# Reordering of the value, score, sum and prefetch stages across the batches of a hand-scheduled cross-attention kernel

A Trainium2 kernel in Tile, reviewed for correctness before it was run.

## The reference

~~~python
import numpy as np
import jax
import jax.numpy as jnp
def _softmax(x, axis=-1):
    return jax.nn.softmax(x, axis=axis)
def _gelu(x):
    return jax.nn.gelu(x, approximate=True)
def _silu(x):
    return jax.nn.silu(x)
def _sigmoid(x):
    return jax.nn.sigmoid(x)
def _layernorm(x, axis=-1, eps=1e-05):
    m = jnp.mean(x, axis=axis, keepdims=True)
    v = jnp.var(x, axis=axis, keepdims=True)
    return (x - m) / jnp.sqrt(v + eps)
def _scatter_add(tgt, idx, src, axis=0):
    return tgt.at[idx].add(src)
def _segment_sum(src, seg, n):
    return jax.ops.segment_sum(src, seg, n)
kernel_name = 'mk_xattn_seq_d1_seqx_r2_d3dc25'
def setup_inputs(seed: int=0):
    np.random.seed(seed)
    _w = jnp.asarray
    def _rec_inputs():
        import jax
        import jax.numpy as jnp
        _rk = jax.random.key(seed)
        x = -0.0003929 + 0.9999 * jax.random.normal(jax.random.fold_in(_rk, 1), (8, 512, 1024), jnp.float32)
        _lenS = 512 - jax.random.randint(jax.random.fold_in(_rk, 7), (8,), 0, max(1, 512 // 4) + 1, jnp.int32)
        _lenS2 = 512 - jax.random.randint(jax.random.fold_in(_rk, 8), (8,), 0, max(1, 512 // 4) + 1, jnp.int32)
        _ctx_2048P = jax.random.normal(jax.random.fold_in(_rk, 11), (8, 16, 1024), jnp.float32)
        _ctx_2048c = jax.random.dirichlet(jax.random.fold_in(_rk, 511), 0.3 * jnp.ones((16,), jnp.float32), (8, 512))
        _ctx_2048t = jnp.einsum('bsk,bkd->bsd', _ctx_2048c, _ctx_2048P)
        _ctx_2048t = _ctx_2048t * jax.lax.rsqrt(jnp.mean(jnp.square(_ctx_2048t)) + 1e-12) * 0.953939
        ctx_2048 = 2.81802e-05 + 1.00001 * (_ctx_2048t + 0.3 * jax.random.normal(jax.random.fold_in(_rk, 611), (8, 512, 1024), jnp.float32))
        return (x, ctx_2048)
    x, ctx_2048 = _rec_inputs()
    def _L0_xattn_setup():
        import jax, jax.numpy as jnp
        import numpy as np
        B, C1, C2, N = (8, 512, 512, 1024)
        D = C2 // 8
        key = jax.random.key(seed)
        ks = jax.random.split(key, 8)
        s1 = 1.0 / np.sqrt(C1)
        s2 = 1.0 / np.sqrt(C2)
        return {'x1': jax.random.normal(ks[0], (B, C1, N), jnp.float32), 'x2': jax.random.normal(ks[1], (B, C2, N), jnp.float32), 'Wq': jax.random.uniform(ks[2], (D, C1), jnp.float32, -s1, s1), 'bq': jax.random.uniform(ks[3], (D,), jnp.float32, -s1, s1), 'Wk': jax.random.uniform(ks[4], (D, C2), jnp.float32, -s2, s2), 'bk': jax.random.uniform(ks[5], (D,), jnp.float32, -s2, s2), 'Wv': jax.random.uniform(ks[6], (C1, C2), jnp.float32, -s2, s2), 'bv': jax.random.uniform(ks[7], (C1,), jnp.float32, -s2, s2)}
    _L0_xattn_all = _L0_xattn_setup()
    _L0_xattn_in = {k: v for k, v in _L0_xattn_all.items() if k in ('Wq', 'bq', 'Wk', 'bk', 'Wv', 'bv')}
    del _L0_xattn_all
    return {'x': x, 'ctx_2048': ctx_2048, 'L0_xattn_Wq': _L0_xattn_in['Wq'], 'L0_xattn_bq': _L0_xattn_in['bq'], 'L0_xattn_Wk': _L0_xattn_in['Wk'], 'L0_xattn_bk': _L0_xattn_in['bk'], 'L0_xattn_Wv': _L0_xattn_in['Wv'], 'L0_xattn_bv': _L0_xattn_in['bv']}
def reference(x, ctx_2048, L0_xattn_Wq, L0_xattn_bq, L0_xattn_Wk, L0_xattn_bk, L0_xattn_Wv, L0_xattn_bv):
    import jax
    import jax.numpy as jnp
    def _L0_xattn_ref(x1, x2, Wq, bq, Wk, bk, Wv, bv):
        import jax, jax.numpy as jnp
        import numpy as np
        B, C1, C2, N = (8, 512, 512, 1024)
        D = C2 // 8
        q = jnp.einsum('bcn,dc->bnd', x1, Wq) + bq
        k = jnp.einsum('bcn,dc->bdn', x2, Wk) + bk[:, None]
        v = jnp.einsum('bcn,dc->bdn', x2, Wv) + bv[:, None]
        attn = jax.nn.softmax(jnp.einsum('bnd,bdm->bnm', q, k), axis=2)
        attn_out = jnp.einsum('bcm,bnm->bcn', v, attn)
        return attn_out + x1
    x = _L0_xattn_ref(x, ctx_2048, L0_xattn_Wq, L0_xattn_bq, L0_xattn_Wk, L0_xattn_bk, L0_xattn_Wv, L0_xattn_bv)
    return x
_drawn_inputs = setup_inputs
def setup_inputs(seed=0):
    import zlib
    import numpy as np
    out = dict(_drawn_inputs(seed))
    spreads = {}
    factors = {'L0_xattn_bq': 2.746, 'L0_xattn_bk': 8.0}
    for name, (base, spread) in spreads.items():
        noise = np.random.default_rng([zlib.crc32(name.encode()), seed]).standard_normal(out[name].shape)
        drawn = base * np.exp(spread * noise) if base else spread * noise
        out[name] = jnp.asarray(drawn.astype(out[name].dtype))
    for name, factor in factors.items():
        out[name] = (out[name] * factor).astype(out[name].dtype)
    return out
~~~

## The kernel before

This version deadlocked:

~~~text
DeadlockException: Deadlock detected!
Tile ps_s_0_3_0_440 (needed by I-441, InstMatmult from kernel.py::85) is waiting for a slot of tag 'sc' of pool 'ps_s' (bufs=1); all of that tag's slots are held by ps_s_0_2_1_409.
Tile es_0_1_406 (needed by I-407, InstTensorCopy from kernel.py::122) is waiting for a slot of tag 'es' of pool 'sb' (bufs=1); all of that tag's slots are held by es_0_0_337.
If the tiles on a line above must be live at the same time, raise bufs= for their tag or give some of them another tag.
  line 394, in kernel: with _tile.TileContext(nc) as tc:
~~~

~~~python
from contextlib import ExitStack
import concourse.bass as bass
import concourse.tile as tile
from concourse import mybir
from concourse.bass import ts
from concourse.bass_isa import ReduceOp
from concourse._compat import with_exitstack
F32 = mybir.dt.float32
FR = mybir.dt.float32r
AF = mybir.ActivationFunctionType
ALU = mybir.AluOpType
AX = mybir.AxisListType
T = 4096.0
SPLIT = 1.0 - 2.0**-13
@with_exitstack
def kernel_body(
    ctx: ExitStack,
    tc: tile.TileContext,
    x1: bass.AP,
    x1T: bass.AP,
    x2: bass.AP,
    wqk: bass.AP,
    bqk: bass.AP,
    wvT: bass.AP,
    bv: bass.AP,
    outT: bass.AP,
):
    nc = tc.nc
    P = 128
    B, C, N = x1.shape
    D = wqk.shape[3]
    CT = C // P
    MT = N // P
    H = 512
    QN = 256
    lo, hi = slice(0, D), slice(D, 2 * D)
    const = ctx.enter_context(tc.tile_pool(name="const", bufs=1))
    sb = ctx.enter_context(tc.tile_pool(name="sb", bufs=1))
    dram = ctx.enter_context(tc.tile_pool(name="dram", bufs=2, space=bass.MemoryType.DRAM))
    ps_a = ctx.enter_context(tc.tile_pool(name="ps_a", bufs=3, space=bass.MemoryType.PSUM))
    ps_s = ctx.enter_context(tc.tile_pool(name="ps_s", bufs=1, space=bass.MemoryType.PSUM))
    wqk_sb = const.tile([P, 2, CT, D], F32, name="wqk_sb")
    bqk_sb = const.tile([P, 2], F32, name="bqk_sb")
    seed = const.tile([P, C], F32, name="bv_seed")
    w = {k: const.tile([P, CT, C], FR, name=f"w{k}") for k in "hld"}
    class Batch:
        def __init__(self, b):
            self.b = b
            self.x, self.c, self.v, self.raw, self.top = {}, {}, {}, {}, {}
            self.e, self.es, self.den, self.r, self.mx = {}, {}, {}, {}, {}
            self.X, self.Y, self.y, self.v4 = {}, {}, {}, {}
            self.xq = lambda h, c: self.x[h][:, c, :]
    def f32(t):
        return t.bitcast(F32)
    def load_x(s, x, *halves):
        for h in halves:
            s.x[h] = sb.tile([P, CT, H], F32, tag="x", name=f"x{s.b}_{x.tensor.name}_{h}", bufs=2)
            nc.sync.dma_start(s.x[h], x[s.b].rearrange("(t p) n -> p t n", p=P)[:, :, ts(h, H)])
    def project(s, which, x):
        ps = ps_s.tile([P, 2, H], F32, tag="sc", name=f"ps_{'qk'[which]}_{s.b}")[:, 0, :]
        for c in range(CT):
            for h, r in ((0, lo), (1, hi)):
                nc.tensor.matmul(
                    ps[r, :], wqk_sb[:, which, c, :], x(h, c), start=(c == 0), stop=(c == CT - 1)
                )
        return ps
    def queries(s):
        ps = project(s, 0, s.xq)
        s.q = sb.tile([P, N], F32, tag="q", name=f"q_{s.b}")
        for h, r in ((0, lo), (1, hi)):
            nc.scalar.activation(s.q[r, ts(h, H)], ps[r, :], AF.Identity, bias=bqk_sb[r, 0:1])
        for h, r, o in ((0, lo, hi), (1, hi, lo)):
            nc.sync.dma_start(s.q[o, ts(h, H)], s.q[r, ts(h, H)])
    def keys(s):
        ps = project(s, 1, lambda h, c: s.x[h][:, c, :])
        s.k = sb.tile([P, H], F32, tag="k", name=f"k_{s.b}")
        nc.scalar.activation(s.k, ps, AF.Identity, bias=bqk_sb[:, 1:2])
    def scores(s, Q, part):
        if part == 0:
            s.raw[Q] = sb.tile([P, MT, QN], F32, tag="raw", name=f"e_{s.b}_{Q}", bufs=3)
        ps = ps_s.tile([P, 2, H], F32, tag="sc", name=f"ps_s_{s.b}_{Q}_{part}")
        for z in range(2):
            i = 2 * part + z
            for g, r in ((0, lo), (1, hi)):
                nc.tensor.matmul(
                    ps[:, g, ts(z, QN)], s.k[r, ts(i, P)], s.q[r, ts(Q, QN)], start=True, stop=True,
                    skip_group_check=True,
                )
        to = s.raw[Q].rearrange("p (g i) n -> p g i n", g=2)[:, :, 2 * part : 2 * part + 2, :]
        nc.scalar.copy(to, ps.rearrange("p g (i n) -> p g i n", i=2))
    def highest(s, Q):
        r = s.raw[Q]
        f = sb.tile([P, 4, QN], F32, tag="fold", name=f"max_{s.b}_{Q}")
        nc.vector.tensor_tensor(f, r[:, 0:4, :], r[:, 4:8, :], ALU.max)
        nc.vector.tensor_tensor(f[:, 0:2, :], f[:, 0:2, :], f[:, 2:4, :], ALU.max)
        nc.vector.tensor_tensor(f[:, 0, :], f[:, 0, :], f[:, 1, :], ALU.max)
        s.top[Q] = sb.tile([P, QN], F32, tag="top", name=f"top_{s.b}_{Q}", bufs=2)
        nc.gpsimd.partition_all_reduce(s.top[Q], f[:, 0, :], P, ReduceOp.max)
    def unit(s, u):
        return s.raw[u // 2][:, :, ts(u % 2, P)]
    def lower(s, u):
        e = unit(s, u)
        top = s.top[u // 2][:, ts(u % 2, P)].unsqueeze(1).to_broadcast([P, MT, P])
        nc.vector.tensor_tensor(e, e, top, ALU.subtract)
    def exponential(s, u):
        e = unit(s, u)
        nc.scalar.activation(e, e, AF.Exp)
    def half_of(k, shape, name):
        return sb.tile(shape, FR, tag=f"k{k}", name=f"k{k}_{name}", bufs=5)
    def high(s, u):
        e = unit(s, u)
        s.e[u] = {"h": half_of("h", [P, MT, P], f"e{s.b}_{u}")}
        nc.scalar.activation(s.e[u]["h"], e, AF.Copy, scale=SPLIT)
    def rests(s, u):
        e, k = unit(s, u), s.e[u]
        k["l"] = half_of("l", [P, MT, P], f"e{s.b}_{u}")
        k["d"] = half_of("d", [P, MT, P], f"e{s.b}_{u}")
        nc.vector.tensor_tensor(k["l"], e, f32(k["h"]), ALU.subtract)
        nc.vector.scalar_tensor_tensor(k["d"], f32(k["l"]), -T, f32(k["h"]), ALU.mult, ALU.add)
    def begin_sum(s, Q):
        s.es[Q] = sb.tile([P, 4, QN], F32, tag="es", name=f"es_{s.b}_{Q}")
        nc.scalar.copy(s.es[Q], s.raw[Q][:, 0:4, :])
        nc.gpsimd.dma_start(s.es[Q], s.raw[Q][:, 4:8, :], accum_op=ALU.add)
    def total(s, Q):
        den = sb.tile([P, 4 * QN], F32, tag="den", name=f"den_{s.b}_{Q}")
        nc.gpsimd.partition_all_reduce(den, s.es[Q].rearrange("p g n -> p (g n)"), P, ReduceOp.add)
        row = dram.tile([1, 4 * QN], F32, tag="row", name=f"row_{s.b}_{Q}")
        nc.sync.dma_start(row, den[0:1, :])
        few = sb.tile([P, 2, 4], F32, tag="few", name=f"few_{s.b}_{Q}", bufs=2)
        with nc.allow_non_contiguous_dma(reason="one row to a column"):
            for t in range(2):
                nc.sync.dma_start(few[:, t, :], row.rearrange("o (g t p) -> t p (o g)", g=4, t=2)[t])
        s.den[Q] = few
    def shares(s, Q):
        r = sb.tile([P, 3, 2], F32, tag="r", name=f"r_{s.b}_{Q}", bufs=2)
        nc.vector.tensor_reduce(r[:, 0, :], s.den[Q], axis=AX.X, op=ALU.add)
        nc.vector.reciprocal(r[:, 0, :], r[:, 0, :])
        nc.vector.tensor_scalar_mul(r[:, 1, :], r[:, 0, :], 1.0 + 1.0 / T)
        nc.vector.tensor_scalar_mul(r[:, 2, :], r[:, 0, :], 1.0 / T)
        s.r[Q] = r
    def chunk(s, k):
        src = s.x[k // 2][:, :, ts(k % 2, QN)]
        p = {z: half_of(z, [P, CT, QN], f"x{s.b}_{k}") for z in "hld"}
        nc.scalar.activation(p["h"], src, AF.Copy, scale=SPLIT)
        s.c[k] = p
        def rest():
            nc.vector.tensor_tensor(p["l"], src, f32(p["h"]), ALU.subtract)
            nc.vector.scalar_tensor_tensor(p["d"], f32(p["l"]), -T, f32(p["h"]), ALU.mult, ALU.add)
        return rest
    def seed_x(s, j):
        s.X[j] = ps_a.tile([P, C], F32, tag="X", name=f"ps_vX_{s.b}_{j}")
        nc.scalar.copy(s.X[j], seed)
    def values(s, j):
        k, cols = s.c[j // 2], ts(j % 2, P)
        s.Y[j] = ps_a.tile([P, C], F32, tag="Y", name=f"ps_vY_{s.b}_{j}")
        for z, ps in (("d", s.Y[j]), ("h", s.X[j]), ("l", s.X[j])):
            for c in range(CT):
                nc.tensor.matmul(
                    ps, k[z][:, c, cols], w[z][:, c, :], start=(z == "d" and c == 0),
                    stop=(z != "h" and c == CT - 1), skip_group_check=True,
                )
    def take_values(s, j):
        s.y[j] = sb.tile([P, C], F32, tag="y", name=f"vy_{s.b}_{j}", bufs=2)
        nc.scalar.copy(s.y[j], s.Y[j])
        if j % 2 == 0:
            s.v4[j // 2] = sb.tile([P, 2, C], F32, tag="v4", name=f"v4_{s.b}_{j // 2}")
        nc.vector.scalar_tensor_tensor(s.v4[j // 2][:, j % 2, :], s.X[j], T + 1.0, s.y[j], ALU.mult, ALU.subtract)
    def high_values(s, p):
        s.v[p] = {z: sb.tile([P, 2, C], FR, tag=f"v{z}{p}", name=f"v{z}_{s.b}_{p}") for z in "hld"}
        nc.scalar.activation(s.v[p]["h"], s.v4[p], AF.Copy, scale=SPLIT / T)
    def rest_values(s, p):
        v = s.v[p]
        nc.vector.scalar_tensor_tensor(v["l"], f32(v["h"]), -T, s.v4[p], ALU.mult, ALU.add)
        nc.vector.tensor_tensor(v["d"], f32(v["h"]), f32(v["l"]), ALU.subtract)
    def results(s, u, hooks=None):
        e = s.e[u]
        X = ps_a.tile([P, C], F32, tag="X", name=f"ps_oX_{s.b}_{u}")
        Y = ps_a.tile([P, C], F32, tag="Y", name=f"ps_oY_{s.b}_{u}")
        for m in range(MT):
            v = s.v[m // 2]
            for z, ps in (("d", Y), ("h", X), ("l", X)):
                nc.tensor.matmul(
                    ps, e[z][:, m, :], v[z][:, m % 2, :], start=(m == 0 and z != "l"),
                    stop=(m == MT - 1 and z != "h"), skip_group_check=True,
                )
            if hooks and m in hooks:
                hooks[m]()
        s.X[u], s.Y[u] = X, Y
    def take_results(s, u):
        r = s.r[u // 2]
        y = sb.tile([P, C], F32, tag="y", name=f"oy_{s.b}_{u}", bufs=2)
        nc.scalar.activation(y, s.Y[u], AF.Identity, scale=r[:, 2, u % 2 : u % 2 + 1])
        o = sb.tile([P, C], F32, tag="o", name=f"o_{s.b}_{u}", bufs=4)
        nc.vector.scalar_tensor_tensor(o, s.X[u], r[:, 1, u % 2 : u % 2 + 1], y, ALU.mult, ALU.subtract)
        nc.gpsimd.dma_start(o, x1T[s.b, ts(u, P), :], accum_op=ALU.add)
        nc.sync.dma_start(outT[s.b, ts(u, P), :], o)
    def split_weights():
        raw = sb.tile([P, CT, C], F32, tag="raw", name="w_raw", bufs=3)
        big = sb.tile([P, CT, C], F32, tag="raw", name="w_big", bufs=3)
        nc.sync.dma_start(raw, wvT)
        yield
        for z in (slice(0, 2), slice(2, 4)):
            nc.scalar.activation(w["h"][:, z], raw[:, z], AF.Copy, scale=SPLIT)
            nc.scalar.mul(big[:, z], raw[:, z], T)
            nc.vector.scalar_tensor_tensor(w["l"][:, z], f32(w["h"][:, z]), -T, big[:, z], ALU.mult, ALU.add)
            nc.vector.tensor_tensor(w["d"][:, z], f32(w["h"][:, z]), f32(w["l"][:, z]), ALU.subtract)
    def head(s):
        nc.scalar.dma_start(wqk_sb, wqk)
        nc.gpsimd.dma_start(bqk_sb, bqk)
        nc.gpsimd.dma_start(seed, bv.broadcast_to([P, C]))
        load_x(s, x2, 0, 1)
        weights = split_weights()
        next(weights)
        x1_sb = {}
        for h in range(2):
            for z in range(2):
                x1_sb[h, z] = t = sb.tile([P, 2, H], F32, tag=f"v{'hl'[z]}{2 + h}", name=f"x1_head_{h}{z}")
                nc.sync.dma_start(
                    t, x1[s.b, 2 * z * P : 2 * (z + 1) * P, ts(h, H)].rearrange("(t p) n -> p t n", p=P)
                )
        warm = const.tile([P, C], F32, name="warm")
        nc.vector.memset(warm, 0.0)
        for i in range(3):
            ps = ps_a.tile([P, C], F32, tag="X", name=f"ps_warm{i}")
            nc.tensor.matmul(ps, warm[:, 0:P], warm, start=True, stop=True)
        nc.scalar.activation(warm[:, 0:1], warm[:, 0:1], AF.Exp)
        rest = chunk(s, 0)
        rest()
        keys(s)
        for _ in weights:
            pass
        nc.scalar.mul(seed, seed, T / (T + 1.0))
        seed_x(s, 0)
        seed_x(s, 1)
        for k in (1, 2, 3):
            chunk(s, k)()
        s.xq = lambda h, c: x1_sb[h, c // 2][:, c % 2, :]
    def soften(s, u):
        lower(s, u)
        exponential(s, u)
    def first_values(s, n):
        for j in range(MT):
            values(s, j)
            if j + 2 < MT:
                seed_x(s, j + 2)
            take_values(s, j)
            if j % 2:
                high_values(s, j // 2)
            if j == 2:
                queries(s)
            if j == 3:
                scores(s, 0, 0)
                scores(s, 0, 1)
                highest(s, 0)
            if j == 4:
                soften(s, 0)
                high(s, 0)
                scores(s, 1, 0)
            if j == 5:
                soften(s, 1)
                high(s, 1)
                rests(s, 0)
                scores(s, 1, 1)
                begin_sum(s, 0)
                load_x(n, x1, 0, 1)
            if j == 6:
                scores(s, 2, 0)
                highest(s, 1)
                rests(s, 1)
            if j == 7:
                soften(s, 2)
                high(s, 2)
                soften(s, 3)
                begin_sum(s, 1)
                scores(s, 2, 1)
                highest(s, 2)
            if j % 2:
                rest_values(s, j // 2)
        total(s, 0)
    def later_values(s, n, p):
        for j in range(MT):
            values(s, j)
            if j in (3, 5):
                scores(s, 2, j // 2 - 1)
            if j == 0:
                take_results(p, MT - 1)
                if n:
                    load_x(n, x1, 0, 1)
                soften(s, 1)
                highest(s, 1)
            else:
                take_values(s, j - 1)
            if j + 2 < MT:
                seed_x(s, j + 2)
            if j in (3, 5, 7):
                high_values(s, j // 2 - 1)
            if j == 1:
                high(s, 0)
                begin_sum(s, 0)
            if j == 2:
                rests(s, 0)
                high(s, 1)
                soften(s, 2)
            if j in (3, 5, 7):
                rest_values(s, j // 2 - 1)
            if j == 4:
                rests(s, 1)
                soften(s, 3)
                high(s, 2)
                total(s, 0)
            if j == 5:
                begin_sum(s, 1)
            if j == 6:
                highest(s, 2)
        take_values(s, MT - 1)
        high_values(s, 3)
        rest_values(s, 3)
    def all_results(s, n):
        for u in range(MT):
            hooks = {0: {1: lambda: scores(s, 3, 0)}, 1: {3: lambda: scores(s, 3, 1)}}.get(u, {})
            if n:
                hooks |= {
                    0: {5: lambda: queries(n)},
                    4: {3: lambda: keys(n)},
                    5: {1: lambda: scores(n, 0, 0), 5: lambda: scores(n, 0, 1)},
                    6: {3: lambda: scores(n, 1, 0)},
                    7: {1: lambda: scores(n, 1, 1)},
                }.get(u, {})
            if u + 4 < MT:
                lower(s, u + 4)
            results(s, u, hooks)
            if n and u == 0:
                load_x(n, x2, 0, 1)
            if u % 2 == 1 and u < 7:
                total(s, u // 2 + 1)
            if u:
                take_results(s, u - 1)
            if 0 < u + 3 < MT:
                high(s, u + 3)
            if u + 4 < MT:
                exponential(s, u + 4)
            if n and u >= 4:
                rest = chunk(n, u - 4)
            if u + 2 < MT:
                rests(s, u + 2)
            if n and u >= 4:
                rest()
            if u == 1:
                highest(s, 3)
            if n and u == 6:
                highest(n, 0)
            if n and u == 7:
                seed_x(n, 0)
                seed_x(n, 1)
                soften(n, 0)
            if u in (1, 3):
                begin_sum(s, u // 2 + 2)
            if u % 2 == 0:
                shares(s, u // 2)
        if not n:
            take_results(s, MT - 1)
    states = [Batch(b) for b in range(B)] + [None]
    with tc.manual_schedule():
        head(states[0])
        for b in range(B):
            s, n = states[b : b + 2]
            if b:
                later_values(s, n, states[b - 1])
            else:
                first_values(s, n)
            all_results(s, n)
_OUT = (8, 1024, 512)
def kernel(x, ctx_2048, L0_xattn_Wq, L0_xattn_bq, L0_xattn_Wk, L0_xattn_bk, L0_xattn_Wv, L0_xattn_bv):
    import numpy as _np
    import concourse.bacc as _bacc
    import concourse.tile as _tile
    from concourse.bass_utils import run_bass_kernel_spmd as _run
    laid = {
        "x1": _np.asarray(x),
        "x1T": _np.asarray(x).transpose(0, 2, 1),
        "x2": _np.asarray(ctx_2048),
        "wqk": _np.stack([_np.asarray(L0_xattn_Wq), _np.asarray(L0_xattn_Wk)]).reshape(2, 64, 4, 128).transpose(3, 0, 2, 1),
        "bqk": _np.stack([_np.asarray(L0_xattn_bq), _np.asarray(L0_xattn_bk)] * 2).reshape(2, 2, 64).transpose(0, 2, 1).reshape(128, 2),
        "wvT": _np.asarray(L0_xattn_Wv).reshape(512, 4, 128).transpose(2, 1, 0),
        "bv": _np.asarray(L0_xattn_bv).reshape(1, 512),
    }
    nc = _bacc.Bacc("TRN2", target_bir_lowering=False, num_devices=1, dynamic_dma_scratch_size=8192)
    arrays, args = {}, []
    for name, a in laid.items():
        a = _np.ascontiguousarray(a)
        arrays[f"in_{name}_dram"] = a
        args.append(nc.dram_tensor(f"in_{name}_dram", a.shape, mybir.dt.from_np(a.dtype), kind="ExternalInput").ap())
    args.append(nc.dram_tensor("out_0_dram", _OUT, F32, kind="ExternalOutput").ap())
    with _tile.TileContext(nc) as tc:
        kernel_body(tc, *args)
    r = _run(nc, [arrays], core_ids=[0])
    return r.results[0]["out_0_dram"].transpose(0, 2, 1)
~~~

## The change

The kernel computes cross-attention for eight batches in a hand-set instruction order, using split float32r products so that three matmuls give close to fp32 accuracy. This version moves several stages so that every single-buffered tile is finished before its successor is first written. `total(s, 0)` precedes the next `begin_sum`, values are split one step earlier, and the last score block moves ahead of the next batch's queries. The next batch's x2 load, the last row maximum and the chunk splits move to match.

~~~diff
--- before.py
+++ after.py
@@ -270,14 +270,14 @@
             if j == 7:
                 soften(s, 2)
                 high(s, 2)
                 soften(s, 3)
+                total(s, 0)
                 begin_sum(s, 1)
                 scores(s, 2, 1)
                 highest(s, 2)
             if j % 2:
                 rest_values(s, j // 2)
-        total(s, 0)
     def later_values(s, n, p):
         for j in range(MT):
             values(s, j)
             if j in (3, 5):
@@ -291,18 +291,18 @@
             else:
                 take_values(s, j - 1)
             if j + 2 < MT:
                 seed_x(s, j + 2)
-            if j in (3, 5, 7):
+            if j in (2, 4, 6):
                 high_values(s, j // 2 - 1)
             if j == 1:
                 high(s, 0)
                 begin_sum(s, 0)
             if j == 2:
                 rests(s, 0)
                 high(s, 1)
                 soften(s, 2)
-            if j in (3, 5, 7):
+            if j in (2, 4, 6):
                 rest_values(s, j // 2 - 1)
             if j == 4:
                 rests(s, 1)
                 soften(s, 3)
@@ -316,21 +316,21 @@
         high_values(s, 3)
         rest_values(s, 3)
     def all_results(s, n):
         for u in range(MT):
-            hooks = {0: {1: lambda: scores(s, 3, 0)}, 1: {3: lambda: scores(s, 3, 1)}}.get(u, {})
+            hooks = {0: {0: lambda: scores(s, 3, 0), 5: lambda: scores(s, 3, 1)}}.get(u, {})
             if n:
                 hooks |= {
-                    0: {5: lambda: queries(n)},
+                    1: {1: lambda: queries(n)},
                     4: {3: lambda: keys(n)},
                     5: {1: lambda: scores(n, 0, 0), 5: lambda: scores(n, 0, 1)},
                     6: {3: lambda: scores(n, 1, 0)},
                     7: {1: lambda: scores(n, 1, 1)},
                 }.get(u, {})
             if u + 4 < MT:
                 lower(s, u + 4)
             results(s, u, hooks)
-            if n and u == 0:
+            if n and u == 1:
                 load_x(n, x2, 0, 1)
             if u % 2 == 1 and u < 7:
                 total(s, u // 2 + 1)
             if u:
@@ -338,15 +338,13 @@
             if 0 < u + 3 < MT:
                 high(s, u + 3)
             if u + 4 < MT:
                 exponential(s, u + 4)
-            if n and u >= 4:
-                rest = chunk(n, u - 4)
             if u + 2 < MT:
                 rests(s, u + 2)
             if n and u >= 4:
-                rest()
-            if u == 1:
+                chunk(n, u - 4)()
+            if u == 0:
                 highest(s, 3)
             if n and u == 6:
                 highest(n, 0)
             if n and u == 7:
~~~

## The check

The check is the build for the chip, then a run in the instruction-level simulator with its race detector on. The run must end, and the outputs must be finite and agree with the reference within bounds. The ways it can end:

A. it passes
B. a data race: two accesses to the same memory (SBUF, PSUM or DRAM) that nothing orders, a PSUM bank conflict among them
C. a semaphore race: a wait that different increments can meet, or an increment or clear that is not ordered with a wait and can change what the wait sees
D. deadlock or hang: instructions wait on each other for ever, whether the build finds the cycle, the simulator stops, or the run times out
E. NaN or inf turns up in an output or on the way
F. wrong values: finite, but they differ from the reference by more than the check allows
G. a read of memory that was never written or still holds another tile's data, or an access out of bounds
H. the build refuses the kernel: no space, an operand or instruction that the hardware rules do not allow, or a check of the builder such as low-precision accumulation
I. the chip stops the program with an error

## The review, before the run

**Slot waits are the main risk**, since the version before stopped there. Each engine issues in code order. If every tile's first write comes after the last access of the tile whose slot it takes, the code order satisfies all waits and no cycle exists. The tags were checked against that rule.

- `es` (1): in `first_values` j=7, `total(s, 0)` now precedes `begin_sum(s, 1)`, so the Pool reduction that frees `es_0` is queued before the DMA that needs `es_1`. Later batches run total 0 at j=4 and sum 1 at j=5. In `all_results`, u=1 runs total 1 then sum 2, u=3 runs total 2 then sum 3, and u=5 runs total 3.
- `v4` (1): `take_values(2)` runs at j=3 in `later_values`. Its predecessor is read by `high_values(0)` and `rest_values(0)`, now at j=2. Pairs 1 and 2 finish at j=4 and j=6, before the first writes at j=5 and j=7. Pair 3 finishes after the loop.
- `q` (1): `scores(s, 3, 1)` runs at u=0, m=5, and `queries(n)` at u=1, m=1, so the old q is dead. `k` is replaced at u=4.
- `x` (2): `queries(n)` reads the x1 tiles at u=1, and `load_x(n, x2, 0, 1)` follows `results` in that trip. Chunks read x2 through u=7, and the next x1 load is at j=0.
- `raw` (3): block 3 is written at u=0, after block 0's last use (`rests(s, 1)` and sum 0). The next batch's block 0 comes at u=5, when blocks 1 and 2 are dead.
- `kh` (5): the tightest points are j=2 (x1–x3, e0, e1) and j=4 (x2, x3, e0–e2). Both need exactly five. `kl` and `kd` need at most four there. At u=4..7 `kh` needs four at most.
- `top` (2), `fold`, `den`, `few`, `r`, `y`, `o`: each is read before its slot is needed. `r[3]` survives to `take_results(p, MT - 1)` at j=0.
- `sc` (1): each matmul group is followed by its ACT read before the next group.
- PSUM X (3): `seed_x(n, 0)` and `seed_x(n, 1)` at u=7 sit beside oX_7, making three. oX_6 was taken earlier in that trip. oX_7 is taken at j=0 before `seed_x(s, 2)`. Y holds at most two.

**Data order.** `highest(s, 3)` at u=0 follows both score hooks and precedes `lower(s, 6)` at u=2. Block 2's maximum precedes `lower(s, 4)`. Each `begin_sum` follows both exponentials of its block. `high`, `rests` and `results` stay in that order for each unit. The `xq` lambda reads `self.x` when `queries(n)` runs, while it still names x1.

**Last batch.** `n` is None, so only the score hooks remain. The final `take_results` uses `r[3]` from u=6.

**Space.** SBUF adds up to about 219,296 bytes per partition. The 224 KiB partition less the 8,192-byte scratch is 221,184, so it fits narrowly. PSUM is 3+3+2 = 8 banks.

**Numerics.** With x = h+l and w = wh+wl/T, (T+1)X − Y = T·x·w. The seed T/(T+1)·bv becomes T·bv. The output scales 1+1/T and 1/T match.

**Written bits.** The Trainium skill's PSUM page says a matmul without the first flag adds to ACT-written data only where the bits are set. `ps_warm0..2` set them on X, and `results` rewrites whole banks with `start=True` afterwards. This holds if the three warm tiles take three different slots.

**Races and reads.** Every buffer is a tracked tile, including the DRAM `row`. Score banks are separate for the two row groups. Projection halves use different quadrants. All of q is written by ACT or DMA before it is read.

**Least trust:** the seeded X banks in `head`, because they rely on slot rotation. That code is unchanged. Next is the turnover of `raw`, `sc` and `q` over u=0 and u=1, which the trace above closes.

A 79%, B 2%, C 1%, D 9%, E 1%, F 4%, G 1%, H 2%, I 1%.

Forecast: A

## The result

The version passed the check.

## Why

**What the earlier run decides.** In code order, the old j=7 trip of `first_values` had `begin_sum(s, 1)`, then `scores(s, 2, 1)` and `highest(s, 2)`; `total(s, 0)` came only after the loop.

The report's numbers fit this. Tile `es_0_1_406` is first written by I-407, the ACT copy in `begin_sum`. The next tile is `ps_s_0_2_1_409`, so the one number between, 408, is the accumulate DMA on the Pool queue.

The holder `es_0_0` was written first, at j=5. Its last reader, the Pool reduction in `total(s, 0)`, stood after the waiter. I-407 waited for that reduction. The reduction stood on Pool behind the DMA, which needs I-407, and behind the reduction in `highest(s, 2)`, which needs an ACT copy queued behind I-407.

The `sc` line follows from this. `ps_s_0_2_1` could not be emptied by the blocked ACT, and PE had gone on to the hook that needed its slot. The reduction's data were complete and `es_0_0` was still held, so Pool evidently kept code order under `tc.manual_schedule()`.

**`es` now.** `total(s, 0)` stands directly before `begin_sum(s, 1)`, so the release precedes the wait on every queue. Putting the two lines the other way round would leave the DMA ahead of the reduction on Pool again and restore the cycle (not run).

**`v4` in later batches.** `take_values(s, 2)` runs at j=3 and first writes pair 1. With the old `if j in (3, 5, 7):`, pair 0 was still to be read by `rest_values`, later on the same engine, DVE. That would block batch 1; the old build never showed it (not run). With `if j in (2, 4, 6):`, pair 0 is complete after `take_values(s, 1)` and fully read at j=2.

**`q` and `sc`.** The old hooks put `queries(n)` at u=0, m=5 and `scores(s, 3, 1)` at u=1, m=3. The ACT write of the new q would have waited for that PE read of the old q. The PE read would have waited for the `sc` slot, which ACT still had to empty: a second cycle by reading (not run). Now `5: lambda: scores(s, 3, 1)` is in u=0 and `1: {1: lambda: queries(n)}` follows.

**`x`.** `queries(n)` reads x1 through `self.x` at u=1, and `load_x(n, x2, 0, 1)` moved to `if n and u == 1:` after `results`. Left at u=0, it would have rebound `self.x` to x2 before the moved query projection, giving queries of the wrong tensor (not run).

**Row maximum.** `highest(s, 3)` at u=0 follows both score hooks and precedes `lower(s, 6)` at u=2.

**Chunk splits.** `chunk(n, u - 4)()` leaves the order on ACT and on DVE as it was, since `rests` issues nothing on ACT.

**Numerics.** With l of the weights scaled by T, (T+1)X − Y = T·x·w. The seed, multiplied by T/(T+1), becomes T·bv. The change does not touch this.

**What stays open.** One passing run does not say which moves were needed beyond `es`. No bounds or errors are shown.

## On a chip

The Trainium skill's PSUM page says that written bits carry over from earlier kernels, so the seeded X banks depend on `ps_warm0` to `ps_warm2` reaching three different slots; the code suggests this, but no slot assignment is shown. How the chip rounds float32r, on which the split with `SPLIT` rests, is settled by nothing shown.

## The review in hindsight

The forecast was right. The deciding step was the slot rule, "every tile's first write comes after the last access of the tile whose slot it takes", applied tag by tag. Under `es` it named the order on Pool that the old report turned on, and under `v4` and `q` it closed two places that the old build had not reached.

One premise was stated without support: "Each engine issues in code order." The old report supports it for Pool, because `es_0_0` stayed held although the data for its last reduction were ready.

The space total is given without its terms. Adding the declared tiles with 32-byte padding does give 219,296 bytes, 1,888 below the limit used there. By that count a second `es` slot of 4,096 bytes would not fit while the other `bufs` stay as they are, and the PSUM pools already take all eight banks, so with those counts kept reordering was the practical remedy.

## What to carry to other kernels

In a hand-ordered kernel with single-buffered tags, list for each tag the last access of the old tile, usually a reader, and the first writer of the new one, and require that access to come first in code order. Where the writer comes first instead, check what else stands between them on the same queues, because the reader may be blocked by work that needs the writer. The deadlock report here names the tiles stuck where the build stopped and says nothing of code it had not reached, so repeat the check in later loops and other trips. When a load is moved, check which names it rebinds for readers that run later.
